# A change to a kernel

A Trainium2 kernel in raw Bass. Each change is traced through the code before it is run; then its result is given, and at the end why.

## The inputs

From the reference program:

~~~python
kernel_name = 'mk_sandwich_d1_jaxref_r8_7ac624'
~~~

The reference program's inputs, by name, type and shape:

~~~text
L0_attn_hidden_states: float32 [4, 256, 512]
L0_attn_Wq: float32 [4096, 512]
L0_attn_Wk_down: float32 [256, 512]
L0_attn_Wv_down: float32 [256, 512]
L0_attn_Wk_up: float32 [1024, 256]
L0_attn_Wv_up: float32 [1024, 256]
L0_attn_Wo: float32 [512, 4096]
L0_ffn_gate_w: float32 [16, 512]
L0_ffn_w_gate_up: float32 [16, 256, 512]
L0_ffn_w_down: float32 [16, 512, 128]
L0_ffn_shared_w_gate_up: float32 [1024, 512]
L0_ffn_shared_w_down: float32 [512, 512]
~~~

## The kernel

This version passes the check below. Parts that the changes do not touch are left out, as marked.

~~~python
from contextlib import ExitStack
import concourse.bass as bass
from concourse import mybir
ALU = mybir.AluOpType
ACT = mybir.ActivationFunctionType
AX_X = mybir.AxisListType.X
F32 = mybir.dt.float32
F32R = mybir.dt.float32r
P = 128
EPS = 1e-5
MASKED = -1e30
B, S, HID = 4, 256, 512
NG, HPG, D = 8, 4, 128
T = B * S
TILES = T // P
CH = HID // P
PAIR = 2 * S
STEPS = 8
NSTEP = NG * STEPS
QT = (slice(0, P), slice(P, 3 * P))
SMAX = 4
NE, INTER, SHARED = 16, 128, 512
NX = NE + SHARED // INTER
HALF = 512
UNITS = 2 * NX
def build_program(nc, x, w_lat, w_q, w_o, w_kv, w_gate, w_gu, w_dn, out):
# ... lines 27 to 29 left out
    with top:
        def sem(name):
            return top.enter_context(nc.semaphore(name))
        def allocate(stack):
            return lambda name, shape, dt=F32: stack.enter_context(nc.sbuf_tensor(name, shape, dt))
        psS = top.enter_context(nc.psum_tensor("psS", [P, 2, 512], F32))
        psT = top.enter_context(nc.psum_tensor("psT", [P, 2, 512], F32))
        psO = top.enter_context(nc.psum_tensor("psO", [P, 512], F32))
        psQ = top.enter_context(nc.psum_tensor("psQ", [P, 512], F32))
        psW = top.enter_context(nc.psum_tensor("psW", [P, 512], F32))
        psKV = top.enter_context(nc.psum_tensor("psKV", [P, 512], F32))
        bank_gate = [psS[:, 0, :], psS[:, 1, :]]
        bank_up = [psT[:, 0, :], psT[:, 1, :]]
        bank_down = [psO[:], psQ[:], psW[:], psKV[:]]
        bank_turn = [psS[:, t % 2, :] for t in range(TILES)]
        bank_turn += [psQ[:], psKV[:], psQ[:], psKV[:], psT[:, 1, :], psQ[:], psKV[:], psW[:]]
        bank_first_up = psS[:, 1, :]
        bank_last_tile = psT[:, 0, :]
        bank_logits = psT[:, 0, :]
        bank_lat = [psT[:, 0, :], psT[:, 1, :], psO[:]]
        sb = allocate(top)
        ident = sb("ident", [P, P])
        mask = sb("mask", [P, 3 * P])
        zero = sb("zero", [P, 1])
        waiter = sb("waiter", [P, 4])
        xT_hi = sb("xT_hi", [P, CH, T], F32R)
        xT_lo = sb("xT_lo", [P, CH, T], F32R)
# ... lines 57 to 62 left out
        rstd = sb("rstd", [P, TILES])
        shift = sb("shift", [P, TILES])
# ... lines 65 to 71 left out
        x_in = sa("x_in", [P, TILES, HID])
        wl_raw = sa("wl_raw", [P, CH, HID])
        wl_hi = sa("wl_hi", [P, CH, HID], F32R)
        wl_lo = sa("wl_lo", [P, CH, HID], F32R)
# ... lines 76 to 81 left out
        def pair_of(name, shape, dt=F32R):
            return sa(f"{name}_hi", shape, dt), sa(f"{name}_lo", shape, dt)
# ... lines 84 to 115 left out
        def cut_weights(j):
            gu_hi[j] = sf(f"gu_hi{j}", [P, CH, 256], F32R)
            gu_lo[j] = sf(f"gu_lo{j}", [P, CH, 256], F32R)
            dn_hi[j] = sf(f"dn_hi{j}", [P, HID], F32R)
            dn_lo[j] = sf(f"dn_lo{j}", [P, HID], F32R)
# ... lines 121 to 131 left out
        first = sf("first", [P, TILES, NE])
# ... lines 133 to 145 left out
        wl_landed = sem("wl_landed")
# ... lines 147 to 156 left out
        bn_done = sem("bn_done")
        aggr_done = sem("aggr_done")
        veps_done = sem("veps_done")
        rstd_done = sem("rstd_done")
        shift_done = sem("shift_done")
        normed = sem("normed")
        x1_added_pool = sem("x1_added_pool")
        x1_added_dve = sem("x1_added_dve")
        turn_mm = sem("turn_mm")
        xT_hi_done = sem("xT_hi_done")
        xT_lo_done = sem("xT_lo_done")
        wl_hi_done = sem("wl_hi_done")
        wl_lo_done = sem("wl_lo_done")
        lat_mm = sem("lat_mm")
        lat_even_done = sem("lat_even_done")
        lat_odd_done = sem("lat_odd_done")
        lat_k_hi_done = sem("lat_k_hi_done")
        lat_k_lo_done = sem("lat_k_lo_done")
        wk_hi_done = sem("wk_hi_done")
        wk_cut = sem("wk_cut")
# ... lines 177 to 180 left out
        score_mm = sem("score_mm")
# ... lines 182 to 199 left out
        w_added = sem("w_added")
# ... lines 201 to 206 left out
        router_step = sem("router_step")
# ... lines 208 to 211 left out
        g_mm = sem("g_mm")
        u_mm = sem("u_mm")
        silu_done = sem("silu_done")
        hid_done = sem("hid_done")
# ... lines 216 to 221 left out
        y_added_pool = sem("y_added_pool")
        def fp(t):
            return t.bitcast(F32)
        def wait(eng, s, value):
            if not (isinstance(value, int) and value <= 0):
                eng.wait_ge(s, value)
        order = [("x", p) for p in range(4)]
        order += [("a", 0), ("b", 0), ("a", 1), ("b", 1), ("a", 2), ("a", 3), ("b", 2), ("b", 3)]
        order += [("y", p) for p in range(4)]
        nth = {what: i for i, what in enumerate(order)}
        def groups(eng, body):
            body(0, True, False)
            with eng.Fori(1, NG - 1) as g:
                body(g, False, False)
            body(NG - 1, False, True)
        block = top.enter_context(nc.Block())
        @block.sync
        def _(sp):
            for i in range(4):
                sp.dma_start(x_in[:, 2 * i:2 * i + 2, :], x_tiles[:, 2 * i:2 * i + 2, :]).then_inc(x_in_landed[i], 16)
                if i == 1:
                    sp.dma_start(wl_raw[:], w_lat.rearrange("p (c n) -> p c n", c=CH)).then_inc(wl_landed, 16)
            def pieces(g, first, last):
                if first:
# ... lines 246 to 285 left out
        def _(pool):
            nc.gpsimd.memset(ident[:], 0.0).then_inc(const_step, 1)
            nc.gpsimd.memset(neg_half[:], -0.5).then_inc(const_step, 1)
            nc.gpsimd.memset(zero[:], 0.0).then_inc(const_step, 1)
            pool.wait_ge(const_step, 3)
            nc.gpsimd.affine_select(out=ident[:], in_=ident[:], compare_op=ALU.not_equal, fill=1.0, base=0,
                                    pattern=[[-1, P]], channel_multiplier=1).then_inc(consts_ready, 1)
            def scale_and_shift(what):
                i, t = nth[what], 2 * what[1]
                pool.wait_ge(veps_done, 2 * i + 2)
                nc.gpsimd.tensor_tensor(rstd[:, t:t + 2], veps[:, t:t + 2], neg_half[:], ALU.pow).then_inc(rstd_done, 1)
                pool.wait_ge(rstd_done, i + 1)
                nc.gpsimd.tensor_tensor(shift[:, t:t + 2], neg_mean[:, t:t + 2], rstd[:, t:t + 2],
                                        ALU.mult).then_inc(shift_done, 1)
            for p in range(4):
                scale_and_shift(("x", p))
            def round_to(dst, src):
                z = zero[:]
                for n in src.shape[2:]:
                    z = z.rearrange("p (a b) -> p a b", b=1) if len(z.shape) < len(src.shape) else z
                return nc.gpsimd.tensor_tensor(dst, src, z.to_broadcast(list(src.shape)), ALU.add)
            def cut_queries(g, h, first):
                if not first:
                    wait(pool, q_mm, 8 * g + h - 3)
                wait(pool, raw_landed[2 * (h % 2)], 32 * g + 16 * (h // 2) + 16)
                src = raw[:, 2 * (h % 2), :].rearrange("p (c d) -> p c d", c=CH)
                round_to(wq_hi[:, h], src).then_inc(wq_hi_done, 1)
                wait(pool, wq_hi_done, 4 * g + h + 1)
                nc.gpsimd.tensor_tensor(wq_lo[:, h], src, fp(wq_hi[:, h]), ALU.subtract).then_inc(wq_cut, 1)
            def cut_keys(g, first):
                wait(pool, wkv_landed, 16 * g + 16)
                if not first:
                    wait(pool, kv_mm, 4 * g)
                round_to(wk_hi[:], wkv[:, 0]).then_inc(wk_hi_done, 1)
                wait(pool, wk_hi_done, g + 1)
                nc.gpsimd.tensor_tensor(wk_lo[:], wkv[:, 0], fp(wk_hi[:]), ALU.subtract).then_inc(wk_cut, 1)
            def cut_outputs(g, h, first):
                if first:
                    pool.wait_ge(lat_mm, 8)
                elif h == 0:
                    wait(pool, w_mm, 8 * g - 8)
                wait(pool, raw_landed[2 * (h % 2) + 1], 32 * g + 16 * (h // 2) + 16)
                src = raw[:, 2 * (h % 2) + 1, :]
                slot = g % 2
                round_to(wo_hi[:, slot, h], src).then_inc(wo_hi_done, 1)
                wait(pool, wo_hi_done, 4 * g + h + 1)
                nc.gpsimd.tensor_tensor(wo_lo[:, slot, h], src, fp(wo_hi[:, slot, h]),
                                        ALU.subtract).then_inc(wo_cut, 1)
            def cut(g, first, last):
# ... lines 335 to 342 left out
                cut_keys(0, True)
                nc.gpsimd.memset(mask[:], 0.0).then_inc(const_step, 1)
                pool.wait_ge(const_step, 4)
                for at in (0, 2 * P):
                    nc.gpsimd.affine_select(out=mask[:, at:at + P], in_=mask[:, at:at + P], compare_op=ALU.is_ge,
                                            fill=MASKED, base=0, pattern=[[-1, P]],
                                            channel_multiplier=1).then_inc(consts_ready, 1)
                for h in range(1, HPG):
                    cut_queries(0, h, True)
                nc.gpsimd.memset(acc[:, TILES - 2:, :], 0.0).then_inc(acc_zeroed, 1)
                for h in range(HPG):
                    cut_outputs(0, h, True)
            groups(pool, cut)
            def residual(p):
                pool.wait_ge(x1_landed[p], 16)
                for k in range(2):
                    t = 2 * p + k
                    pool.wait_ge(normed, 2 * nth["a", p] + k + 1)
                    nc.gpsimd.tensor_tensor(x1[:, t, :], x1[:, t, :], acc[:, t, :], ALU.add).then_inc(x1_added_pool, 1)
            def cut_gate_up(i, j, first):
                e = 2 * i + j
                wait(pool, gu_landed[j], 16 * i + 16)
                if not first:
                    wait(pool, u_mm, 2 * e - 2)
                round_to(gu_hi[j][:], gu_raw[j][:]).then_inc(gu_hi_done, 1)
                wait(pool, gu_hi_done, e + 1)
                nc.gpsimd.tensor_tensor(gu_lo[j][:], gu_raw[j][:], fp(gu_hi[j][:]), ALU.subtract).then_inc(gu_cut, 1)
            def cut_down(i, j, first):
                e = 2 * i + j
                wait(pool, dn_landed[j], 16 * i + 16)
                if not first:
                    wait(pool, d_mm, 8 * e - 8)
                round_to(dn_hi[j][:], dn_raw[j][:]).then_inc(dn_hi_done, 1)
                wait(pool, dn_hi_done, e + 1)
                nc.gpsimd.tensor_tensor(dn_lo[j][:], dn_raw[j][:], fp(dn_hi[j][:]), ALU.subtract).then_inc(dn_cut, 1)
            scale_and_shift(("a", 0))
            residual(0)
            scale_and_shift(("b", 0))
            pool.wait_ge(o_mm, NSTEP - 4)
            cut_gate_up(0, 0, True)
            scale_and_shift(("a", 1))
            residual(1)
            pool.wait_ge(gate_landed, 16)
            round_to(w_g_cut[:, :, 0, :], w_g[:]).then_inc(gate_hi_done, 1)
            pool.wait_ge(gate_hi_done, 1)
            nc.gpsimd.tensor_tensor(w_g_cut[:, :, 1, :], w_g[:], fp(w_g_cut[:, :, 0, :]),
                                    ALU.subtract).then_inc(gate_cut, 1)
            scale_and_shift(("b", 1))
            scale_and_shift(("a", 2))
            cut_down(0, 0, True)
            for what in (("a", 3), ("b", 2), ("b", 3)):
                scale_and_shift(what)
            pool.wait_ge(score_mm, 2 * NSTEP)
            cut_gate_up(0, 1, True)
            cut_down(0, 1, True)
            with pool.Fori(1, NX // 2) as pair:
                for j in range(2):
                    cut_gate_up(pair, j, False)
                    cut_down(pair, j, False)
            for p in range(4):
                scale_and_shift(("y", p))
                for t in ((), (0, 1, 2, 3), (), ())[p]:
                    pool.wait_ge(normed, 2 * nth["y", 0] + t + 1)
                    nc.gpsimd.tensor_tensor(acc2[:, t, :], acc2[:, t, :], x1[:, t, :],
                                            ALU.add).then_inc(y_added_pool, 1)
        @block.tensor
        def _(pe):
            def three(dst, hi_l, lo_l, hi_r, lo_r, start, stop):
                nc.tensor.matmul(dst, hi_l, hi_r, start=start, stop=False)
                nc.tensor.matmul(dst, hi_l, lo_r, start=False, stop=False)
                return nc.tensor.matmul(dst, lo_l, hi_r, start=False, stop=stop)
            def turn(i, src):
                for c in range(CH):
                    mm = nc.tensor.transpose(bank_turn[i][:, c * P:(c + 1) * P], src[:, c * P:(c + 1) * P], ident[:])
                mm.then_inc(turn_mm, 1)
            pe.wait_ge(consts_ready, 1)
            for t in range(4):
                pe.wait_ge(normed, t + 1)
                wait(pe, xT_lo_done, t - 1)
                turn(t, x_in[:, t, :])
            def latents(j):
                half, hp = j // 4, j % 4
                pe.wait_ge(xT_lo_done, 4 * half + 4)
                wait(pe, lat_even_done, 4 * (j - 2))
                wait(pe, lat_odd_done, 4 * (j - 2))
                rows = slice(hp * P, (hp + 1) * P)
                cols = slice(half * PAIR, (half + 1) * PAIR)
                for c in range(CH):
                    if j == 0:
                        pe.wait_ge(wl_lo_done, c + 1)
                    mm = three(bank_lat[j % 3], wl_hi[:, c, rows], wl_lo[:, c, rows],
                               xT_hi[:, c, cols], xT_lo[:, c, cols], c == 0, c == CH - 1)
                mm.then_inc(lat_mm, 1)
            for j in range(4):
                latents(j)
                t = 4 + j
                pe.wait_ge(normed, t + 1)
                wait(pe, xT_lo_done, t - 1)
                turn(t, x_in[:, t, :])
            def keys(u, par):
                cols = slice(par * PAIR, (par + 1) * PAIR)
                for c in range(2):
                    mm = three(psKV[:], wk_hi[:, c, :], wk_lo[:, c, :], lat_k_hi[:, c, cols], lat_k_lo[:, c, cols],
                               c == 0, c == 1)
                mm.then_inc(kv_mm, 1)
# ... lines 448 to 454 left out
            def queries(h, par):
                for c in range(CH):
                    mm = three(psQ[:], wq_hi[:, h, c, :], wq_lo[:, h, c, :],
                               xT_hi[:, c, par * PAIR:(par + 1) * PAIR], xT_lo[:, c, par * PAIR:(par + 1) * PAIR],
                               c == 0, c == CH - 1)
                mm.then_inc(q_mm, 1)
# ... lines 461 to 508 left out
            for h in range(HPG):
# ... lines 510 to 520 left out
                if h == 1:
                    scores(0, 0)
            def gate_up_tiles(part, bank, p):
                cols, at = slice(p * 2 * P, (p + 1) * 2 * P), slice(p % 2 * 2 * P, (p % 2 + 1) * 2 * P)
                weights = slice(part * P, (part + 1) * P)
                for c in range(CH):
                    mm = three(bank[:, at], gu_hi[0][:, c, weights], gu_lo[0][:, c, weights],
                               xT_hi[:, c, cols], xT_lo[:, c, cols], c == 0, c == CH - 1)
                return mm
            def turn_x1(t):
                pe.wait_ge(normed, 2 * nth["b", t // 2] + t % 2 + 1)
                bank_read, count = ((q_lo_done, NSTEP), (kv_lo_done, 4 * NG), (xT_lo_done, TILES + 1),
                                    (xT_lo_done, TILES + 2), (pT_lo_done, NSTEP), (xT_lo_done, TILES + 3),
                                    (xT_lo_done, TILES + 4), (w_added, NSTEP))[t]
                pe.wait_ge(bank_read, count)
                turn(TILES + t, xn[:, t % 4, :])
            def steps(g, first, last):
                for l in range(STEPS):
                    n = STEPS * g + l
                    par, s = l // 4, l % 4
# ... lines 541 to 580 left out
            def logits_by_expert(th):
                if th == 0:
                    pe.wait_ge(gate_cut, 1)
                    pe.wait_ge(o_lo_done, NSTEP)
                else:
                    pe.wait_ge(by_expert_done, th)
                cols = slice(th * HALF, (th + 1) * HALF)
                for c in range(CH):
                    weights = w_g_cut[:, c, :, :].rearrange("p a e -> p (a e)")
                    nc.tensor.matmul(psO[0:2 * NE, :], weights, xT_hi[:, c, cols], start=c == 0, stop=False)
                    mm = nc.tensor.matmul(psO[0:2 * NE, :], weights, xT_lo[:, c, cols], start=False, stop=c == CH - 1)
                mm.then_inc(by_expert_mm, 1)
            def logits_by_token(th):
                pe.wait_ge(by_expert_done, th + 1)
                if th == 0:
                    pe.wait_ge(w_added, NSTEP)
                for t in range(4 * th, 4 * th + 4):
                    for part in range(2):
                        mm = nc.tensor.matmul(bank_logits[:, t * NE:(t + 1) * NE], by_expert[:, t * P:(t + 1) * P],
                                              ident[0:2 * NE, part * NE:(part + 1) * NE],
                                              start=part == 0, stop=part == 1)
                mm.then_inc(router_mm, 1)
            def gate(w, e, th, j, first):
                if th == 0:
                    wait(pe, gu_cut, e + 1)
                if not first:
                    wait(pe, silu_done, w - 1)
                cols = slice(th * HALF, (th + 1) * HALF)
                for c in range(CH):
                    mm = three(bank_gate[th], gu_hi[j][:, c, 0:P], gu_lo[j][:, c, 0:P],
                               xT_hi[:, c, cols], xT_lo[:, c, cols], c == 0, c == CH - 1)
                mm.then_inc(g_mm, 1)
            def up(w, th, j, first):
                if not first:
                    wait(pe, hid_done, w - 1)
                cols = slice(th * HALF, (th + 1) * HALF)
                for c in range(CH):
                    mm = three(bank_up[th], gu_hi[j][:, c, P:2 * P], gu_lo[j][:, c, P:2 * P],
                               xT_hi[:, c, cols], xT_lo[:, c, cols], c == 0, c == CH - 1)
                mm.then_inc(u_mm, 1)
            def down(w, e, th, j, first):
                wait(pe, hid_lo_done, w + 1)
                if th == 0:
                    wait(pe, dn_cut, e + 1)
                for i in range(4):
                    if not first:
                        wait(pe, d_added, 4 * w + i - 3)
                    elif w == 0 and i == 0:
                        pe.wait_ge(by_expert_done, 2)
                    at = slice(i * P, (i + 1) * P)
                    three(bank_down[i], hid_hi[th][:, at], hid_lo[th][:, at], dn_hi[j][:], dn_lo[j][:],
                          True, True).then_inc(d_mm, 1)
            pe.wait_ge(xT_lo_done, TILES + 4)
            gate_up_tiles(0, bank_gate[0], 1).then_inc(g_mm, 1)
            gate_up_tiles(1, bank_first_up, 1).then_inc(u_mm, 1)
            logits_by_expert(0)
            logits_by_token(0)
            turn_x1(4)
            turn_x1(5)
            pe.wait_ge(xT_lo_done, TILES + 6)
            pe.wait_ge(hid_done, 1)
            gate_up_tiles(0, bank_gate[1], 2)
            turn_x1(6)
            turn_x1(7)
            gate_up_tiles(1, bank_up[1], 2)
            pe.wait_ge(xT_lo_done, 2 * TILES)
            logits_by_expert(1)
            gate_up_tiles(0, bank_gate[1], 3).then_inc(g_mm, 1)
            logits_by_token(1)
            gate_up_tiles(1, bank_up[1], 3).then_inc(u_mm, 1)
            def pair_units(i, first, last):
                for j in range(2):
                    for th in range(2):
                        w = 4 * i + 2 * j + th
                        if last and w == UNITS - 1:
                            down(w - 1, NX - 1, 0, 1, False)
                        if not (first and w < 2):
                            gate(w, 2 * i + j, th, j, False)
                            if first and w == 2:
                                pe.wait_ge(router_step, 2)
                            up(w, th, j, False)
                        if last and w == UNITS - 1:
                            down(w, NX - 1, 1, 1, False)
                        elif not (first and j == 0 and th == 0):
                            pj, pth = (j, 0) if th == 1 else (1 - j, 1)
                            down(w - 1, 2 * i + j - (1 - th), pth, pj, first and j == 0)
# ... lines 667 to 671 left out
        def _(dve):
            def stats(what, src):
                i, t = nth[what], 2 * what[1]
                for k in range(2):
                    nc.vector.bn_stats(bn[:, t + k, :], src[:, t + k, :]).then_inc(bn_done, 1)
                for k in range(2):
                    dve.wait_ge(bn_done, 2 * i + k + 1)
                    nc.vector.bn_aggr(mean_var[:, t + k, :], bn[:, t + k, :]).then_inc(aggr_done, 1)
                dve.wait_ge(aggr_done, 2 * i + 2)
                nc.vector.tensor_scalar(veps[:, t:t + 2], mean_var[:, t:t + 2, 1], EPS, None,
                                        ALU.add).then_inc(veps_done, 1)
                nc.vector.tensor_scalar(neg_mean[:, t:t + 2], mean_var[:, t:t + 2, 0], -1.0, None,
                                        ALU.mult).then_inc(veps_done, 1)
            def turned(i):
                t = i % TILES
                dve.wait_ge(xT_hi_done, i + 1)
                nc.vector.tensor_tensor(xT_lo[:, :, t * P:(t + 1) * P],
                                        bank_turn[i].rearrange("p (c q) -> p c q", c=CH),
                                        fp(xT_hi[:, :, t * P:(t + 1) * P]), ALU.subtract).then_inc(xT_lo_done, 1)
            def latent_low(c):
                dve.wait_ge(wl_hi_done, c + 1)
                nc.vector.tensor_tensor(wl_lo[:, c, :], wl_raw[:, c, :], fp(wl_hi[:, c, :]),
                                        ALU.subtract).then_inc(wl_lo_done, 1)
            def x_stats(p):
                dve.wait_ge(x_in_landed[p], 16)
                stats(("x", p), x_in)
            x_stats(0)
            x_stats(1)
            turned(0)
            turned(1)
            latent_low(0)
            turned(2)
            turned(3)
            for c in range(1, CH):
                latent_low(c)
            x_stats(2)
            x_stats(3)
            def latents(j, e, copy):
                half, hp = j // 4, j % 4
                src = bank_lat[j % 3][64 * e:64 * e + 64, :].rearrange("p (b t c r) -> p r c b t", b=2, t=32, c=4)
                for r in range(2):
                    for i, part in enumerate((lat_k, lat_v)):
                        dst = part[64 * r:64 * r + 64, :, half * PAIR:(half + 1) * PAIR].rearrange(
                            "p c (b t) -> p c b t", b=2)[:, :, :, (2 * hp + e) * 32:(2 * hp + e) * 32 + 32]
                        copy(dst, src[:, r, 2 * i:2 * i + 2])
            def odd_latents(j):
                dve.wait_ge(lat_mm, j + 1)
                latents(j, 1, lambda d, s: nc.vector.tensor_copy(d, s).then_inc(lat_odd_done, 1))
            def keys_low(half):
                dve.wait_ge(lat_k_hi_done, half + 1)
                cols = slice(half * PAIR, (half + 1) * PAIR)
                nc.vector.tensor_tensor(lat_k_lo[:, :, cols], lat_k[:, :, cols], fp(lat_k_hi[:, :, cols]),
                                        ALU.subtract).then_inc(lat_k_lo_done, 1)
            for j in range(4):
                odd_latents(j)
                turned(4 + j)
            keys_low(0)
            def low_part(count_sem, count, dst_lo, src, dst_hi, done):
                wait(dve, count_sem, count)
                nc.vector.tensor_tensor(dst_lo, src, fp(dst_hi), ALU.subtract).then_inc(done, 1)
            def k_low(count, par):
                low_part(kv_hi_done, count, k_lo[par][:], psKV[:], k_hi[par][:], kv_lo_done)
            def v_low(count, par):
                low_part(kv_hi_done, count, v_lo[par][:].rearrange("p t d -> p (t d)"), psKV[:],
                    v_hi[par][:].rearrange("p t d -> p (t d)"), kv_lo_done)
            def q_low(count, par, h):
                low_part(q_hi_done, count, q_lo[par][:, h], psQ[:].rearrange("p (b t q) -> p b t q", b=2, t=2)[:, :, 1, :],
                    q_hi[par][:, h], q_lo_done)
            def row_max(n, l):
                for j in range(2):
                    wait(dve, score_mm, 2 * n + j + 1)
                    if j == 0:
                        wait(dve, pT_mm, n - 1)
                    nc.vector.memset(waiter[:, 2 * (l % 2) + j:2 * (l % 2) + j + 1], 0.0)
                    for qt, ks in enumerate((slice(0, P), slice(P, 3 * P))):
                        nc.vector.tensor_tensor_reduce(
                            out=s_sb[l % 2][:, j, ks], in0=psS[:, j, ks], in1=mask[:, ks],
                            scale=float(D) ** -0.5, scalar=-3e38, op0=ALU.add, op1=ALU.max,
                            accum_out=smax[:, l % 2, 2 * j + qt:2 * j + qt + 1]).then_inc(score_max, 1)
                wait(dve, score_max, SMAX * n + SMAX)
                nc.vector.tensor_scalar(nmax[:, l % 2, :], smax[:, l % 2, :], -1.0, None,
                                        ALU.mult).then_inc(nmax_done, 1)
            def normalise_probs(n, l):
                wait(dve, exp_done, 4 * n + 4)
                nc.vector.reciprocal(rinv[:, l % 2, :], rsum[:, l % 2, :]).then_inc(rinv_done, 1)
                wait(dve, rinv_done, n + 1)
                for i in range(4):
                    p = s_sb[l % 2][:, i // 2, QT[i % 2]]
                    nc.vector.tensor_scalar(p, p, rinv[:, l % 2, i:i + 1], None, ALU.mult).then_inc(prob_done, 1)
            dve.wait_ge(consts_ready, 3)
            for h in range(HPG):
                q_low(h + 1, 0, h)
                if h < 2:
                    (k_low if h == 0 else v_low)(h + 1, 0)
                odd_latents(4 + h)
                if h == 1:
                    row_max(0, 0)
                if h == 2:
                    normalise_probs(0, 0)
            keys_low(1)
            dve.wait_ge(acc_zeroed, 1)
            def attn_stats(p):
                dve.wait_ge(w_added, NSTEP - 8 + 2 * p + 2)
                stats(("a", p), acc)
            def residual(p):
                dve.wait_ge(x1_landed[p], 16)
                for k in range(2):
                    t = 2 * p + k
                    dve.wait_ge(normed, 2 * nth["a", p] + k + 1)
                    nc.vector.tensor_tensor(x1[:, t, :], x1[:, t, :], acc[:, t, :], ALU.add).then_inc(x1_added_dve, 1)
            def x1_stats(p):
                if p < 2:
                    dve.wait_ge(x1_added_pool, 2 * p + 2)
                else:
                    dve.wait_ge(x1_added_dve, 2 * p - 2)
                stats(("b", p), x1)
            def add_tile(m, lm, bank=None, first=False):
                wait(dve, w_mm, m + 1)
                if first:
                    nc.vector.tensor_copy(acc[:, lm, :], psW[:]).then_inc(w_added, 1)
                    return
                nc.vector.tensor_tensor(acc[:, lm, :], acc[:, lm, :], psW[:] if bank is None else bank,
                                        ALU.add).then_inc(w_added, 1)
            def steps(g, first, last):
                for l in range(STEPS):
                    n = STEPS * g + l
                    par, s = l // 4, l % 4
                    if not (last and l == STEPS - 1):
                        row_max(n + 1, (l + 1) % STEPS)
                    wait(dve, pT_hi_done, n + 1)
                    nc.vector.tensor_tensor(pT_lo[:], psT[:].rearrange("p a b -> p (a b)")[:, 0:768], fp(pT_hi[:]),
                                            ALU.subtract).then_inc(pT_lo_done, 1)
                    if not (last and par == 1):
                        q_low(n + 5, 1 - par, s)
                        if s == 0:
                            k_low(4 * g + 2 * par + 3, 1 - par)
                        if s == 1:
                            v_low(4 * g + 2 * par + 4, 1 - par)
                    if last:
                        if l == 4:
                            attn_stats(0)
                        if l == 5:
                            x1_stats(0)
                        if l == 6:
                            attn_stats(1)
                    if not (last and l == STEPS - 1):
                        normalise_probs(n + 1, (l + 1) % STEPS)
                    if not (first and l < 2):
                        add_tile(n - 2, (l - 2) % STEPS, first=first)
                    if last and l == 7:
                        x1_stats(1)
                    wait(dve, o_hi_done, n + 1)
                    b_in, hp = s // 2, l % 2
                    nc.vector.tensor_tensor(o_lo[:, b_in, 2 * hp:2 * hp + 2, :],
                                            psO[:].rearrange("p (j q) -> p j q", j=2),
                                            fp(o_hi[:, b_in, 2 * hp:2 * hp + 2, :]), ALU.subtract).then_inc(o_lo_done, 1)
                    if last and l == 6:
                        turned(TILES)
                        turned(TILES + 1)
# ... lines 831 to 835 left out
            turned(TILES + 3)
            add_tile(NSTEP - 1, 7, bank_last_tile)
            attn_stats(3)
            x1_stats(2)
            def hidden(w, th, bank):
                wait(dve, silu_done, w + 1)
                wait(dve, u_mm, w + 1)
                nc.vector.tensor_tensor(hid[th][:], silu[th][:], bank, ALU.mult).then_inc(hid_done, 1)
            def hidden_low(w, th):
                wait(dve, hid_hi_done, w + 1)
                nc.vector.tensor_tensor(hid_lo[th][:], hid[th][:], fp(hid_hi[th][:]),
                                        ALU.subtract).then_inc(hid_lo_done, 1)
            hidden(0, 0, bank_first_up)
            residual(3)
# ... lines 850 to 854 left out
            def then(ins):
                done[0] += 1
                ins.then_inc(router_step, 1)
                dve.wait_ge(router_step, done[0])
            def spread(t):
                return t[:].rearrange("p (t a) -> p t a", a=1).to_broadcast([P, TILES, NE])
# ... lines 861 to 863 left out
            then(nc.vector.tensor_tensor(probs[:], logits, spread(top1), ALU.subtract))
            nc.vector.memset(comb[:, NE:NX, :], 1.0).then_inc(router_step, 1)
            done[0] += 1
            for e in range(NE):
# ... lines 868 to 899 left out
            def y_stats(p):
                dve.wait_ge(d_added, 4 * UNITS - 8 + 2 * p + 2)
                stats(("y", p), acc2)
            def pair_units(i, first, last):
                for j in range(2):
                    for th in range(2):
                        w = 4 * i + 2 * j + th
                        if last and w == UNITS - 1:
                            dve.wait_ge(comb_e_done, NX)
                            add_down(w - 1, 0, 1, False)
                            y_stats(0)
                            y_stats(1)
                        if not (first and w == 0):
                            if not (first and w == 1):
                                hidden(w, th, bank_up[th])
                            hidden_low(w, th)
                        if last and w == UNITS - 1:
                            for p in (2, 3):
                                add_down(w, 1, 1, False, range(2 * p - 4, 2 * p - 2))
                                y_stats(p)
                        elif not (first and j == 0 and th == 0):
                            pj, pth = (j, 0) if th == 1 else (1 - j, 1)
                            if pth == 0:
                                wait(dve, comb_e_done, 2 * i + j + 1)
                            add_down(w - 1, pth, pj, first and w <= 2)
                        if th == 0:
                            nc.vector.tensor_copy(comb_e[:, j, :].rearrange("p (a t) -> p a t", a=1),
                                                  comb[:, bass.ds(2 * i + j, 1), :]).then_inc(comb_e_done, 1)
            pair_units(0, True, False)
            with dve.Fori(1, NX // 2 - 1) as i:
                pair_units(i, False, False)
            pair_units(NX // 2 - 1, False, True)
            for t in range(4, TILES):
                dve.wait_ge(normed, 2 * nth["y", 0] + t + 1)
                nc.vector.tensor_tensor(acc2[:, t, :], acc2[:, t, :], x1[:, t, :], ALU.add).then_inc(y_added_dve, 1)
        @block.scalar
        def _(act):
            def copy(dst, src):
                return nc.scalar.activation(dst, src, ACT.Copy)
            def normalise(what, dst, src):
                act.wait_ge(shift_done, nth[what] + 1)
                for k in range(2):
                    t = 2 * what[1] + k
                    nc.scalar.activation(dst[:, t % dst.shape[1], :], src[:, t, :], ACT.Identity,
                                         scale=rstd[:, t:t + 1], bias=shift[:, t:t + 1]).then_inc(normed, 1)
            def turned(i):
                t = i % TILES
                act.wait_ge(turn_mm, i + 1)
                copy(xT_hi[:, :, t * P:(t + 1) * P],
                     bank_turn[i].rearrange("p (c q) -> p c q", c=CH)).then_inc(xT_hi_done, 1)
            def even_latents(j):
                act.wait_ge(lat_mm, j + 1)
                half, hp = j // 4, j % 4
                src = bank_lat[j % 3][0:64, :].rearrange("p (b t c r) -> p r c b t", b=2, t=32, c=4)
                for r in range(2):
                    for i, part in enumerate((lat_k, lat_v)):
                        dst = part[64 * r:64 * r + 64, :, half * PAIR:(half + 1) * PAIR].rearrange(
                            "p c (b t) -> p c b t", b=2)[:, :, :, 2 * hp * 32:2 * hp * 32 + 32]
                        copy(dst, src[:, r, 2 * i:2 * i + 2]).then_inc(lat_even_done, 1)
            def latent_high(c):
                copy(wl_hi[:, c, :], wl_raw[:, c, :]).then_inc(wl_hi_done, 1)
            normalise(("x", 0), x_in, x_in)
            normalise(("x", 1), x_in, x_in)
            turned(0)
            turned(1)
            act.wait_ge(wl_landed, 16)
            latent_high(0)
            turned(2)
            turned(3)
            for c in range(1, CH):
                latent_high(c)
            normalise(("x", 2), x_in, x_in)
            normalise(("x", 3), x_in, x_in)
            def keys_high(half):
                act.wait_ge(lat_even_done, 16 * half + 16)
                act.wait_ge(lat_odd_done, 16 * half + 16)
                cols = slice(half * PAIR, (half + 1) * PAIR)
                copy(lat_k_hi[:, :, cols], lat_k[:, :, cols]).then_inc(lat_k_hi_done, 1)
# ... lines 978 to 981 left out
            def k_high(count, par):
                wait(act, kv_mm, count)
                copy(k_first[par][:], psKV[:].rearrange("p (b t k) -> p b t k", b=2, t=2)[:, :, 0, :])
                copy(k_hi[par][:], psKV[:]).then_inc(kv_hi_done, 1)
            def v_high(count, par):
                wait(act, kv_mm, count)
                copy(v_hi[par][:].rearrange("p t d -> p (t d)"), psKV[:]).then_inc(kv_hi_done, 1)
            def q_high(count, par, h):
                wait(act, q_mm, count)
                tiles = psQ[:].rearrange("p (b t q) -> p b t q", b=2, t=2)
                copy(q_first[par][:, h], tiles[:, :, 0, :])
                copy(q_hi[par][:, h], tiles[:, :, 1, :]).then_inc(q_hi_done, 1)
# ... lines 994 to 1007 left out
            def steps(g, first, last):
                for l in range(STEPS):
                    n = STEPS * g + l
                    par, s = l // 4, l % 4
                    wait(act, pT_mm, n + 1)
                    wait(act, o_mm, n)
                    copy(pT_hi[:], psT[:].rearrange("p a b -> p (a b)")[:, 0:768]).then_inc(pT_hi_done, 1)
                    if not (last and l == STEPS - 1):
                        exponentials(n + 1, (l + 1) % STEPS)
                    if not (last and par == 1):
                        q_high(n + 5, 1 - par, s)
                        if s == 0:
                            k_high(4 * g + 2 * par + 3, 1 - par)
                        if s == 1:
                            v_high(4 * g + 2 * par + 4, 1 - par)
                    wait(act, o_mm, n + 1)
                    b_in, hp = s // 2, l % 2
                    if not (first and l < 4):
                        wait(act, w_mm, n - 2 if hp == 0 else n - 3)
                    copy(o_hi[:, b_in, 2 * hp:2 * hp + 2, :],
                         psO[:].rearrange("p (j q) -> p j q", j=2)).then_inc(o_hi_done, 1)
                    if last and l == 4:
                        normalise(("a", 0), acc, acc)
                    if last and l == 5:
                        normalise(("b", 0), xn, x1)
                    if last and l == 6:
                        turned(TILES)
                        turned(TILES + 1)
                        normalise(("a", 1), acc, acc)
                    if last and l == 7:
                        normalise(("b", 1), xn, x1)
            groups(act, steps)
            def by_expert_copy(th):
                act.wait_ge(by_expert_mm, th + 1)
                copy(by_expert[:, th * HALF:(th + 1) * HALF], psO[0:2 * NE, :]).then_inc(by_expert_done, 1)
            def silu_gate(w, th):
                wait(act, g_mm, w + 1)
                wait(act, hid_done, w - 1)
                nc.scalar.activation(silu[th][:], bank_gate[th], ACT.Silu).then_inc(silu_done, 1)
            def hidden_high(w, th):
                wait(act, hid_done, w + 1)
                wait(act, d_mm, 4 * w - 4)
                copy(hid_hi[th][:], hid[th][:]).then_inc(hid_hi_done, 1)
            normalise(("a", 2), acc, acc)
# ... lines 1052 to 1064 left out
            silu_gate(1, 1)
            act.wait_ge(router_step, 2)
            nc.scalar.activation(probs[:], probs[:], ACT.Exp).then_inc(router_exp, 1)
            hidden_high(1, 1)
# ... lines 1069 to 1082 left out
def kernel(L0_attn_hidden_states, L0_attn_Wq, L0_attn_Wk_down, L0_attn_Wv_down, L0_attn_Wk_up, L0_attn_Wv_up,
# ... lines 1084 to 1098 left out
    up = _np.stack([_np.asarray(L0_attn_Wk_up), _np.asarray(L0_attn_Wv_up)]).reshape(2, NG, D, 2, P)
# ... lines 1100 to 1110 left out
    args = [nc.dram_tensor(n, a.shape, _mybir.dt.from_np(a.dtype), kind="ExternalInput").ap()
            for n, a in arrays.items()]
    args.append(nc.dram_tensor("out", (T, HID), _mybir.dt.float32, kind="ExternalOutput").ap())
# ... lines 1114 to 1117 left out
~~~

## The check

Each version is built for the chip and then run in the instruction-level simulator with its race detector on. The run must end, and the outputs must be finite and agree with the reference within bounds. A version can fail by a data race, a semaphore race, a deadlock, NaN or inf, wrong values, a read of memory that it has not written, or a refusal by the build. The simulator fills memory that was never written with NaN and refuses most reads of bytes that still belong to an earlier tile.

## Change 1, to the kernel above

~~~diff
--- before.py
+++ after.py
@@ -41,11 +41,11 @@
         bank_gate = [psS[:, 0, :], psS[:, 1, :]]
         bank_up = [psT[:, 0, :], psT[:, 1, :]]
         bank_down = [psO[:], psQ[:], psW[:], psKV[:]]
-        bank_turn = [psS[:, t % 2, :] for t in range(TILES)]
-        bank_turn += [psQ[:], psKV[:], psQ[:], psKV[:], psT[:, 1, :], psQ[:], psKV[:], psW[:]]
+        bank_turn = [psS[:, 0, :], psS[:, 1, :], psQ[:], psW[:]] + [psS[:, t % 2, :] for t in range(4)]
+        bank_turn += [psQ[:], psKV[:], psQ[:], psKV[:], psT[:, 1, :], psQ[:], psKV[:], psQ[:]]
         bank_first_up = psS[:, 1, :]
         bank_last_tile = psT[:, 0, :]
-        bank_logits = psT[:, 0, :]
+        bank_logits = psW[:]
         bank_lat = [psT[:, 0, :], psT[:, 1, :], psO[:]]
         sb = allocate(top)
         ident = sb("ident", [P, P])
@@ -160,6 +160,7 @@
         rstd_done = sem("rstd_done")
         shift_done = sem("shift_done")
         normed = sem("normed")
+        normed_dve = sem("normed_dve")
         x1_added_pool = sem("x1_added_pool")
         x1_added_dve = sem("x1_added_dve")
         turn_mm = sem("turn_mm")
@@ -167,6 +168,8 @@
         xT_lo_done = sem("xT_lo_done")
         wl_hi_done = sem("wl_hi_done")
         wl_lo_done = sem("wl_lo_done")
+        wl_hi_done_pool = sem("wl_hi_done_pool")
+        wl_cut_pool = sem("wl_cut_pool")
         lat_mm = sem("lat_mm")
         lat_even_done = sem("lat_even_done")
         lat_odd_done = sem("lat_odd_done")
@@ -229,6 +232,9 @@
         order += [("a", 0), ("b", 0), ("a", 1), ("b", 1), ("a", 2), ("a", 3), ("b", 2), ("b", 3)]
         order += [("y", p) for p in range(4)]
         nth = {what: i for i, what in enumerate(order)}
+        def normed_count(what, k):
+            i = nth[what]
+            return i + 1 if i < 2 else 2 * i + k - 1
         def groups(eng, body):
             body(0, True, False)
             with eng.Fori(1, NG - 1) as g:
@@ -297,13 +303,21 @@
                 pool.wait_ge(rstd_done, i + 1)
                 nc.gpsimd.tensor_tensor(shift[:, t:t + 2], neg_mean[:, t:t + 2], rstd[:, t:t + 2],
                                         ALU.mult).then_inc(shift_done, 1)
-            for p in range(4):
-                scale_and_shift(("x", p))
             def round_to(dst, src):
                 z = zero[:]
                 for n in src.shape[2:]:
                     z = z.rearrange("p (a b) -> p a b", b=1) if len(z.shape) < len(src.shape) else z
                 return nc.gpsimd.tensor_tensor(dst, src, z.to_broadcast(list(src.shape)), ALU.add)
+            scale_and_shift(("x", 0))
+            scale_and_shift(("x", 1))
+            pool.wait_ge(wl_landed, 16)
+            for i, c in enumerate((2, 3)):
+                round_to(wl_hi[:, c, :], wl_raw[:, c, :]).then_inc(wl_hi_done_pool, 1)
+                pool.wait_ge(wl_hi_done_pool, i + 1)
+                nc.gpsimd.tensor_tensor(wl_lo[:, c, :], wl_raw[:, c, :], fp(wl_hi[:, c, :]),
+                                        ALU.subtract).then_inc(wl_cut_pool, 1)
+            scale_and_shift(("x", 2))
+            scale_and_shift(("x", 3))
             def cut_queries(g, h, first):
                 if not first:
                     wait(pool, q_mm, 8 * g + h - 3)
@@ -357,13 +371,13 @@
                 pool.wait_ge(x1_landed[p], 16)
                 for k in range(2):
                     t = 2 * p + k
-                    pool.wait_ge(normed, 2 * nth["a", p] + k + 1)
+                    pool.wait_ge(normed, normed_count(("a", p), k))
                     nc.gpsimd.tensor_tensor(x1[:, t, :], x1[:, t, :], acc[:, t, :], ALU.add).then_inc(x1_added_pool, 1)
             def cut_gate_up(i, j, first):
                 e = 2 * i + j
                 wait(pool, gu_landed[j], 16 * i + 16)
                 if not first:
-                    wait(pool, u_mm, 2 * e - 2)
+                    wait(pool, u_mm, 2 * e - 1)
                 round_to(gu_hi[j][:], gu_raw[j][:]).then_inc(gu_hi_done, 1)
                 wait(pool, gu_hi_done, e + 1)
                 nc.gpsimd.tensor_tensor(gu_lo[j][:], gu_raw[j][:], fp(gu_hi[j][:]), ALU.subtract).then_inc(gu_cut, 1)
@@ -389,11 +403,11 @@
                                     ALU.subtract).then_inc(gate_cut, 1)
             scale_and_shift(("b", 1))
             scale_and_shift(("a", 2))
-            cut_down(0, 0, True)
+            pool.wait_ge(score_mm, 2 * NSTEP)
+            cut_gate_up(0, 1, True)
             for what in (("a", 3), ("b", 2), ("b", 3)):
                 scale_and_shift(what)
-            pool.wait_ge(score_mm, 2 * NSTEP)
-            cut_gate_up(0, 1, True)
+            cut_down(0, 0, True)
             cut_down(0, 1, True)
             with pool.Fori(1, NX // 2) as pair:
                 for j in range(2):
@@ -402,7 +416,7 @@
             for p in range(4):
                 scale_and_shift(("y", p))
                 for t in ((), (0, 1, 2, 3), (), ())[p]:
-                    pool.wait_ge(normed, 2 * nth["y", 0] + t + 1)
+                    pool.wait_ge(normed, normed_count(("y", t // 2), t % 2))
                     nc.gpsimd.tensor_tensor(acc2[:, t, :], acc2[:, t, :], x1[:, t, :],
                                             ALU.add).then_inc(y_added_pool, 1)
         @block.tensor
@@ -417,8 +431,7 @@
                 mm.then_inc(turn_mm, 1)
             pe.wait_ge(consts_ready, 1)
             for t in range(4):
-                pe.wait_ge(normed, t + 1)
-                wait(pe, xT_lo_done, t - 1)
+                pe.wait_ge(normed_dve if t % 2 else normed, t // 2 + 1)
                 turn(t, x_in[:, t, :])
             def latents(j):
                 half, hp = j // 4, j % 4
@@ -429,14 +442,14 @@
                 cols = slice(half * PAIR, (half + 1) * PAIR)
                 for c in range(CH):
                     if j == 0:
-                        pe.wait_ge(wl_lo_done, c + 1)
+                        pe.wait_ge(wl_lo_done if c < 2 else wl_cut_pool, c % 2 + 1)
                     mm = three(bank_lat[j % 3], wl_hi[:, c, rows], wl_lo[:, c, rows],
                                xT_hi[:, c, cols], xT_lo[:, c, cols], c == 0, c == CH - 1)
                 mm.then_inc(lat_mm, 1)
             for j in range(4):
                 latents(j)
                 t = 4 + j
-                pe.wait_ge(normed, t + 1)
+                pe.wait_ge(normed, normed_count(("x", t // 2), t % 2))
                 wait(pe, xT_lo_done, t - 1)
                 turn(t, x_in[:, t, :])
             def keys(u, par):
@@ -528,10 +541,10 @@
                                xT_hi[:, c, cols], xT_lo[:, c, cols], c == 0, c == CH - 1)
                 return mm
             def turn_x1(t):
-                pe.wait_ge(normed, 2 * nth["b", t // 2] + t % 2 + 1)
+                pe.wait_ge(normed, normed_count(("b", t // 2), t % 2))
                 bank_read, count = ((q_lo_done, NSTEP), (kv_lo_done, 4 * NG), (xT_lo_done, TILES + 1),
                                     (xT_lo_done, TILES + 2), (pT_lo_done, NSTEP), (xT_lo_done, TILES + 3),
-                                    (xT_lo_done, TILES + 4), (w_added, NSTEP))[t]
+                                    (xT_lo_done, TILES + 4), (xT_lo_done, TILES + 6))[t]
                 pe.wait_ge(bank_read, count)
                 turn(TILES + t, xn[:, t % 4, :])
             def steps(g, first, last):
@@ -627,6 +640,8 @@
                         wait(pe, d_added, 4 * w + i - 3)
                     elif w == 0 and i == 0:
                         pe.wait_ge(by_expert_done, 2)
+                    elif w == 0 and i == 2:
+                        pe.wait_ge(router_step, 2)
                     at = slice(i * P, (i + 1) * P)
                     three(bank_down[i], hid_hi[th][:, at], hid_lo[th][:, at], dn_hi[j][:], dn_lo[j][:],
                           True, True).then_inc(d_mm, 1)
@@ -634,13 +649,14 @@
             gate_up_tiles(0, bank_gate[0], 1).then_inc(g_mm, 1)
             gate_up_tiles(1, bank_first_up, 1).then_inc(u_mm, 1)
             logits_by_expert(0)
+            gate(2, 1, 0, 1, False)
             logits_by_token(0)
             turn_x1(4)
             turn_x1(5)
-            pe.wait_ge(xT_lo_done, TILES + 6)
+            up(2, 0, 1, False)
+            turn_x1(6)
             pe.wait_ge(hid_done, 1)
             gate_up_tiles(0, bank_gate[1], 2)
-            turn_x1(6)
             turn_x1(7)
             gate_up_tiles(1, bank_up[1], 2)
             pe.wait_ge(xT_lo_done, 2 * TILES)
@@ -654,10 +670,11 @@
                         w = 4 * i + 2 * j + th
                         if last and w == UNITS - 1:
                             down(w - 1, NX - 1, 0, 1, False)
-                        if not (first and w < 2):
+                        if first and w == 2:
+                            gate(3, 1, 1, 1, False)
+                            up(3, 1, 1, False)
+                        elif not first:
                             gate(w, 2 * i + j, th, j, False)
-                            if first and w == 2:
-                                pe.wait_ge(router_step, 2)
                             up(w, th, j, False)
                         if last and w == UNITS - 1:
                             down(w, NX - 1, 1, 1, False)
@@ -695,15 +712,21 @@
             def x_stats(p):
                 dve.wait_ge(x_in_landed[p], 16)
                 stats(("x", p), x_in)
+            def normalise_second(p):
+                dve.wait_ge(shift_done, p + 1)
+                t = 2 * p + 1
+                nc.vector.tensor_scalar(x_in[:, t, :], x_in[:, t, :], rstd[:, t:t + 1], shift[:, t:t + 1],
+                                        ALU.mult, ALU.add).then_inc(normed_dve, 1)
             x_stats(0)
             x_stats(1)
+            normalise_second(0)
+            normalise_second(1)
             turned(0)
             turned(1)
             latent_low(0)
             turned(2)
             turned(3)
-            for c in range(1, CH):
-                latent_low(c)
+            latent_low(1)
             x_stats(2)
             x_stats(3)
             def latents(j, e, copy):
@@ -768,7 +791,6 @@
                     row_max(0, 0)
                 if h == 2:
                     normalise_probs(0, 0)
-            keys_low(1)
             dve.wait_ge(acc_zeroed, 1)
             def attn_stats(p):
                 dve.wait_ge(w_added, NSTEP - 8 + 2 * p + 2)
@@ -777,7 +799,7 @@
                 dve.wait_ge(x1_landed[p], 16)
                 for k in range(2):
                     t = 2 * p + k
-                    dve.wait_ge(normed, 2 * nth["a", p] + k + 1)
+                    dve.wait_ge(normed, normed_count(("a", p), k))
                     nc.vector.tensor_tensor(x1[:, t, :], x1[:, t, :], acc[:, t, :], ALU.add).then_inc(x1_added_dve, 1)
             def x1_stats(p):
                 if p < 2:
@@ -801,6 +823,8 @@
                     wait(dve, pT_hi_done, n + 1)
                     nc.vector.tensor_tensor(pT_lo[:], psT[:].rearrange("p a b -> p (a b)")[:, 0:768], fp(pT_hi[:]),
                                             ALU.subtract).then_inc(pT_lo_done, 1)
+                    if first and l == 0:
+                        keys_low(1)
                     if not (last and par == 1):
                         q_low(n + 5, 1 - par, s)
                         if s == 0:
@@ -839,7 +863,7 @@
             x1_stats(2)
             def hidden(w, th, bank):
                 wait(dve, silu_done, w + 1)
-                wait(dve, u_mm, w + 1)
+                wait(dve, u_mm, 3 if isinstance(w, int) and w == 1 else w + 1)
                 nc.vector.tensor_tensor(hid[th][:], silu[th][:], bank, ALU.mult).then_inc(hid_done, 1)
             def hidden_low(w, th):
                 wait(dve, hid_hi_done, w + 1)
@@ -930,7 +954,7 @@
                 pair_units(i, False, False)
             pair_units(NX // 2 - 1, False, True)
             for t in range(4, TILES):
-                dve.wait_ge(normed, 2 * nth["y", 0] + t + 1)
+                dve.wait_ge(normed, normed_count(("y", t // 2), t % 2))
                 nc.vector.tensor_tensor(acc2[:, t, :], acc2[:, t, :], x1[:, t, :], ALU.add).then_inc(y_added_dve, 1)
         @block.scalar
         def _(act):
@@ -938,7 +962,7 @@
                 return nc.scalar.activation(dst, src, ACT.Copy)
             def normalise(what, dst, src):
                 act.wait_ge(shift_done, nth[what] + 1)
-                for k in range(2):
+                for k in range(1 if nth[what] < 2 else 2):
                     t = 2 * what[1] + k
                     nc.scalar.activation(dst[:, t % dst.shape[1], :], src[:, t, :], ACT.Identity,
                                          scale=rstd[:, t:t + 1], bias=shift[:, t:t + 1]).then_inc(normed, 1)
@@ -959,15 +983,14 @@
             def latent_high(c):
                 copy(wl_hi[:, c, :], wl_raw[:, c, :]).then_inc(wl_hi_done, 1)
             normalise(("x", 0), x_in, x_in)
+            turned(0)
             normalise(("x", 1), x_in, x_in)
-            turned(0)
             turned(1)
             act.wait_ge(wl_landed, 16)
             latent_high(0)
             turned(2)
             turned(3)
-            for c in range(1, CH):
-                latent_high(c)
+            latent_high(1)
             normalise(("x", 2), x_in, x_in)
             normalise(("x", 3), x_in, x_in)
             def keys_high(half):
@@ -1041,7 +1064,7 @@
                 act.wait_ge(by_expert_mm, th + 1)
                 copy(by_expert[:, th * HALF:(th + 1) * HALF], psO[0:2 * NE, :]).then_inc(by_expert_done, 1)
             def silu_gate(w, th):
-                wait(act, g_mm, w + 1)
+                wait(act, g_mm, 3 if isinstance(w, int) and w == 1 else w + 1)
                 wait(act, hid_done, w - 1)
                 nc.scalar.activation(silu[th][:], bank_gate[th], ACT.Silu).then_inc(silu_done, 1)
             def hidden_high(w, th):
~~~

### Trace

1. The diff, hunk by hunk.
- Bank table: `bank_turn` for tiles 0..7 becomes psS0, psS1, psQ, psW, psS0, psS1, psS0, psS1; entry 15 moves psW to psQ; `bank_logits` moves psT0 to psW.
- New semaphores `normed_dve`, `wl_hi_done_pool`, `wl_cut_pool`; new `normed_count`.
- Pool: wl chunks 2 and 3 cut there; `residual` counts; `cut_gate_up` waits `2 * e - 1`; `cut_gate_up(0, 1)` moved ahead of `cut_down(0, 0)`.
- PE: first four turns wait differently; `latents(0)` waits on two semaphores; `turn_x1(7)` wait; `down` waits `router_step`; unit 2 gate/up and unit 3 gate/up hoisted.
- DVE: `normalise_second`, fewer `latent_low`, `keys_low(1)` moved, `hidden` wait for w=1.
- ACT: `normalise` does one tile for the first two pairs, `turned(0)` earlier, `silu_gate` wait for w=1.

2. `normed_count`. ACT increments: nth 0 and 1 give one each (total 2), later ones two each. For i=2, k=0: 2+1 = 3; the formula gives 4+0-1 = 3. For i=2, k=1: 4. For i=4: 2+2·2+1 = 7, formula 8-1 = 7. For y, t//2 and t%2 with consecutive nth gives consecutive counts. The formula is exact. All printed users of `normed` changed; a user in the left-out lines cannot be seen.

3. Turns 0..3. PE waits: t=0 `normed`>=1 (x,0 tile 0); t=1 `normed_dve`>=1 (tile 1); t=2 `normed`>=2 (x,1, tile 2); t=3 `normed_dve`>=2 (tile 3). The banks are four different ones, so no `xT_lo_done` wait is needed. ACT order: normalise x0 (tile 0), turned(0) waits `turn_mm`>=1, normalise x1 (tile 2), turned(1). PE's turn 1 needs DVE `normalise_second(0)`, which needs `shift_done`>=1. DVE runs x_stats(0), x_stats(1) first, with no dependence on ACT. No cycle.

4. `normalise_second` operands: `rstd[:, t:t+1]` and `shift[:, t:t+1]` are both F32 [P,1] pointers; in and out are `x_in` F32 SBUF in place. Pool `shift_done` p+1 follows the pair-p increments, and rstd was waited on by Pool. bn_stats on `x_in` preceded, and `veps_done` that led to shift came after aggr, after bn_done. Ordered. All tensors start at partition 0, so quadrants agree.

5. Turns 4..7. Turn 4 uses psS0, last used by turn 0; wait `xT_lo_done`>=3 covers turned(0). Turn 5 uses psS1 from turn 1, wait 4. Turn 6 in psS0 from turn 4, wait 5. Turn 7, wait 6 covers turn 5. The DVE lows run in order, and each waits `xT_hi_done`, so ACT's read is covered. psQ and psW: next writers are `queries` into psQ and the w products into psW. `latents(0)` waits `xT_lo_done`>=4 on PE, so tiles 2 and 3 were read before anything later on PE. Closed by `pe.wait_ge(xT_lo_done, 4 * half + 4)`.

6. wl chunks. ACT does chunks 0 and 1, DVE lows 0 and 1 against `wl_hi_done` 1, 2. Pool does 2 and 3 with `wl_landed`>=16, own counters. `zero` for `round_to` is ready after `const_step` 3, waited by Pool. The shape `wl_hi[:, c, :]` is [P, 512]; `src.shape[2:]` is empty, so z is `zero[:]` with shape [P,1], broadcast to [P,512]. Legal. PE waits: c=0 `wl_lo_done`>=1, c=1 >=2, c=2 `wl_cut_pool`>=1, c=3 >=2. DVE latent_low waited on the ACT high, and Pool waited its own high, so hi is transitively visible. Does DVE itself wait `wl_landed`? `wl_hi_done` follows it through ACT. Does Pool stall in a cycle? `wl_landed` is a DMA without dependence. Pool then does x2 stats, whose veps come from DVE after turned(3), needing PE turns 0..3 only. No cycle. `raw`/`wq` space sharing with wl_raw: `raw` writes in the `pieces` DMA may alias; that code is left out, but `cut_outputs` waits `lat_mm`>=8, suggesting region `sa` is released to others. DVE and ACT readers of wl_raw formerly finished before lat_mm; Pool's reads also precede `wl_cut_pool`, which precedes lat_mm.

7. `keys_low(1)` moved into steps(0), l=0, after pT_lo. It needs `lat_k_hi_done`>=2, with ACT's keys_high(1) in a left-out place before steps presumably. Its consumers are `keys(u, par=1)`, needing `lat_k_lo_done`>=2 in left-out PE lines. Could PE need it before pT_mm(0)? In DVE order it now follows row_max(1) and `pT_hi_done`>=1. row_max(1) needs score_mm 4, whose par is 0 for unit 1, so not par 1 keys. pT_hi needs pT_mm 1, from prob_done. k_low in l=0 is for par 1 count 3, directly after keys_low(1), so kv_mm 3 is needed by ACT's k_high(3), which ACT runs after exponentials(1). exponentials(1) needs nmax for step 1, issued by row_max(1) earlier. Whether PE's steps place keys(par 1) ahead of the transposes of step 0 or scores(1) is left out. In the original, `keys_low(1)` came after the h loop, and PE's keys for par 1 would be in steps l=0, likely after the pT transposes. DVE's `acc_zeroed` wait is unrelated. The lat_k slots: keys_low(1) reads lat_k in a stack which may be freed; unseen.

8. The MoE start on PE. Order: g0, u0 second halves, logits_by_expert(0), gate(2,1,0,1), logits_by_token(0), turn_x1(4), turn_x1(5), up(2), turn_x1(6), wait hid_done 1, and so on. gate(2): waits `gu_cut`>=2, `silu_done`>=1, writes psS0, reads xT cols 0..511, increments g_mm. But are xT columns 0..511 complete? Tiles 0..3 need `xT_lo_done` TILES+4 = 12, waited at the top. `gate_up_tiles(…, 1)` is p=1, cols 256..511; the p=0 half lies in left-out steps.
g_mm sequence: unit 0 → 1, unit 2 → 2, unit 1 → 3 (`gate_up_tiles(0, bank_gate[1], 3)`), unit 3 → 4. `silu_gate(1)` waits 3; correct. silu_gate(2) waits 3, silu_gate(3) waits 4; correct. u_mm: unit 0 → 1, unit 2 → 2, unit 1 → 3, unit 3 → 4. `hidden(1)` waits 3; hidden(2) waits 3; fine.

9. Bank hazards there. gate(2) in psS0 after silu(0): `silu_done`>=1. up(2) writes psT0: `hid_done`>=1 by wait(w-1)=1. Is psT0 free? psT0 held the last w tile (`bank_last_tile`), read by `add_tile(NSTEP-1)`, whose w_added = NSTEP. logits_by_token(0) waits `w_added` NSTEP, earlier on PE. hid 0 reads bank_first_up = psS1, fine. turn_x1(4) uses psT1, waits pT_lo_done NSTEP. turn_x1(5) is psQ, after TILES+3... entry 5's predecessor is turn 2 in psQ; xT_lo_done TILES+3 covers index 2. turn 6 in psKV after turn 3, TILES+4. turn 7 in psQ after turn 5: needs xT_lo_done TILES+6; matches.
gate_up_tiles(0, bank_gate[1], 2) in psS1: u0 sat in psS1, hid_done 1 awaited. It reads xT tiles 4 and 5, needing xT_lo_done TILES+6. The removed line `pe.wait_ge(xT_lo_done, TILES + 6)`: turn_x1(7) holds that wait, but it now comes after `gate_up_tiles(0, bank_gate[1], 2)`. Between turn_x1(5) and that product PE waits: up(2) `hid_done`>=1; turn_x1(6) `normed` for (b,3),0 and `xT_lo_done`>=12; then `hid_done`>=1. Does any imply turned(TILES+5) low is done? This needs DVE's order: `turned(TILES+3)`, add_tile, attn_stats(3), x1_stats(2), hidden(0), residual(3), then left-out lines 850..854, likely x1_stats(3), turned(12), turned(13).10. Step 9 continued. The printed `hidden(0, 0, bank_first_up)` stands before `residual(3)`, and `turned(TILES + 5)` is not printed before it, only `turned` through TILES+3. So `hid_done`>=1 is met before xT_lo for tiles 4 and 5 is written. `normed` for (b,3) rests on x1_stats(3) after `residual(3)`; that chain orders tile 13's subtract only if the left-out DVE lines put `turned(TILES + 5)` ahead of x1_stats(3). No printed wait names it. `turn_x1(6)` asks only for `xT_lo_done`>=12, already met. So `gate_up_tiles(0, bank_gate[1], 2)` reads `xT_hi/xT_lo` columns 512..767 while ACT and DVE may still write tiles 4 and 5. Turn 5 is the PE transpose itself; evacuation of psQ follows on ACT and DVE, and PE issue order does not cover it.

11. Remaining places. `cut_gate_up` for e=2 waits u_mm>=3 (units 0, 2, 1), exactly what slot 0 needs; e=3 waits 5, met by unit 4, whose cut e=2 came earlier. For e≥2 the wait is unit 2e-2, expert e-1, already cut: no cycle. `down(0)` i=2 writes psW after `router_step`>=2, so DVE has read the logits there. psQ and psKV are free after `xT_lo_done` 2·TILES. up(3) waits `hid_done`>=2 for psT1, gate(3) `silu_done`>=2 for psS1; the counters fit.

12. Weighing. Bank moves, counts and the Pool split close. The removed `pe.wait_ge(xT_lo_done, TILES + 6)` leaves the read of columns 512..767 without a printed order; its replacement stands one product too late, inside `turn_x1(7)`. Only the left-out placement of `turned(TILES + 5)` could save it. The forecast is a data race between PE reads and the ACT/DVE writes of xT tiles 4 and 5.

Verdict before the run: it fails with a data race (chance of passing: 27 in 100).

### Result

The version failed with a data race.

~~~text
RaceCondition: Single-core race (core 0)
READ(xT_lo) without proper synchronization with prior op WRITE(xT_lo) which is DVE instruction #1441, but this READ is only synchronized with DVE instructions through #1439.
Prior Instruction I-4106 : DVE TensorTensor wait:S[xT_hi_done]>=13 out=[dt.float32r@xT_lo_set+512:[[4096, 128], [1024, 4], [1, 128]]] in=[dt.float32@psT_set+512:[[1024, 128], [1, 512]], dt.float32@xT_hi_set+512:[[4096, 128], [1024, 4], [1, 128]]] op=AluOpType.subtract  update:S[xT_lo_done]++1
Current Instruction I-2546 :  PE Matmult out=[dt.float32@psS_set+512:[[1024, 128], [1, 256]]] in=[dt.float32r@xT_lo_set+512:[[4096, 128], [1, 256]], dt.float32r@gu_hi0_set:[[1024, 128], [1, 128]]] start_tensor_calc=False stop_tensor_calc=False tile_size=(128, 128) tile_position=(0, 0) 
~~~

## Trying a fix

Steps 9 and 10 found this fault. Column 512 of `xT_lo` begins tile 4; DVE #1441, waiting `xT_hi_done` >= 13, is `turned(TILES + 4)`, while the PE read is ordered only through #1439. The count `TILES + 6` must precede `gate_up_tiles(0, bank_gate[1], 2)`.

~~~diff
--- before.py
+++ after.py
@@ -657,4 +657,5 @@
             turn_x1(6)
             pe.wait_ge(hid_done, 1)
+            pe.wait_ge(xT_lo_done, TILES + 6)
             gate_up_tiles(0, bank_gate[1], 2)
             turn_x1(7)
~~~

The count 14 covers the low parts of tiles 4 and 5, and through `xT_hi_done` the high parts. Both transposes precede the wait on PE, so it adds no evident cycle, and `turn_x1(6)` stays ahead of it. The kept bank moves and the reordered units 1 and 2 agree in the printed counts. The remaining risk is a later fault in left-out router or DVE lines that this race hid; passing is likely. Chance of passing: 84 in 100.

The patched version passed the check.

The run confirms that `pe.wait_ge(xT_lo_done, TILES + 6)` ahead of `gate_up_tiles(0, bank_gate[1], 2)` cures the fault; the patched version was not run on a chip. The product reads both tiles, so the count is no more than it needs. No part of the change is given up, only the illegal overlap. The equal wait in `turn_x1(7)` is now redundant. No hunk was tested alone.

## Why change 1 failed

The rule is the code's semaphore arithmetic together with the Trainium skill's big-picture page: engines run in parallel, and unsynchronised access to the same memory is a real hazard. Before change 1 the standalone wait stood ahead of both `turn_x1(6)` and this product, so the low parts of both tiles were written first. A chip could multiply stale low parts (not run).

The trace in hindsight. The forecast was right, by the real cause. Step 9 decided it, noticing that the deleted wait now sat only in `turn_x1(7)`, after the product; step 10 followed it. Both leaned on left-out DVE lines for both tiles, since neither `turned(TILES + 4)` nor `turned(TILES + 5)` is printed; the message settles tile 4. It names only the DVE write of `xT_lo`, so it does not bear out what step 10 says of `xT_hi` and ACT. Tile 5 lacked the same printed wait, but the message does not name it, and the patched version's count covers both.

Step 11 is false in "For e≥2 the wait is unit 2e-2": at e=2 the count is 3, and the third `u_mm` increment comes from unit 1, as the same step had listed. From e=3 on it holds. Step 7 is also inexact in putting `k_low` "directly after keys_low(1)": the code has `q_low` between them, which does not change its conclusion. Step 7 rested on left-out PE lines; the patched version's pass leaves no fault there in the simulator.

To carry over. When a wait is deleted and another wait is to cover it, check each instruction that relied on the deleted one: some wait (or an explicit drain or a barrier) ahead of it in its engine's order must still imply the last write that it needs, or the last read of what it overwrites.
